# A change to a kernel

A Trainium2 kernel in Tile. Each change is traced through the code before it is run; then its result is given, and at the end why.

## The inputs

The reference program's inputs, by name, type and shape:

~~~text
x: float32 [4096, 64]
adj: float32 [4096, 4096]
L0_gnn_W: float32 [128, 64]
L0_gnn_b: float32 [64]
L1_gnn_r: float32 [1]
L1_gnn_w_att: float32 [128, 1]
L1_gnn_b_att: float32 [1]
L2_gnn_weight: float32 [64, 64]
L2_gnn_bias: float32 [64]
L3_gnn_att_w: float32 [128, 1]
L3_gnn_att_b: float32 [1]
~~~

## The kernel

This version passes the check below. Parts that the changes do not touch are left out, as marked.

~~~python
from contextlib import ExitStack
import numpy as np
import concourse.bass as bass
import concourse.tile as tile
from concourse import mybir
from concourse.masks import make_identity
from concourse._compat import with_exitstack
F32 = mybir.dt.float32
F16 = mybir.dt.float16
I32 = mybir.dt.int32
BF16 = mybir.dt.bfloat16
AF = mybir.ActivationFunctionType
ALU = mybir.AluOpType
AX = mybir.AxisListType
PSUM = bass.MemoryType.PSUM
P = 128
N = 4096
D = 64
NB = N // P
W = 512
NS = N // W
SB = W // P
GB = 4
NG = NB // GB
JG = 2
WW = 1024
NW = N // WW
WB = WW // P
TOP = 1.0 - 2.0**-23
QTOP = 1.0 - 2.0**-22
SMALL = 0.01
SHIFT = 5.0 / 6.0
SERIES0 = -0.2 * (SMALL + SHIFT) ** 2
EXP2 = 2.0**23
CUBE = 0.40763857229728
ROOT = 1.3933509672239
OFF = 0.044942809516658
HIGH = 1.3261200051291
Z_TOP = 0.0655
UNIT = 2.0**16
MEAN_TOP = 1e-10
LN2 = 0.6931471805599453
OFF_EDGE = 255.0
CUT = 27.0
SUP = 512.0
SUP_TOP = 120.0
# ... lines 47 to 62 left out
):
    nc = tc.nc
    V = nc.vector
    const = ctx.enter_context(tc.tile_pool(name="const", bufs=1))
    ident = const.tile([P, P], F32, name="ident")
    make_identity(nc, ident)
    w0_sb = const.tile([2 * D, D], F32, name="w0_sb")
    w2_sb = const.tile([D, D], F32, name="w2_sb")
    given = const.tile([1, 2 * D + 3], F32, name="given")
    given_b = const.tile([P, 2 * D + 3], F32, name="given_b")
# ... lines 73 to 75 left out
    one_row = const.tile([1, P], F32, name="one_row")
# ... lines 77 to 80 left out
    c1, c3 = const.tile([P, 1], F32, name="c1"), const.tile([P, 1], F32, name="c3")
    ident16 = const.tile([P, P], F16, name="ident16")
    def load_adj(s, g):
        a = apool.tile([P, GB, W], F32, name="adj_sb")
        cols = slice(s % 2 * W, s % 2 * W + W)
        nc.sync.dma_start(a, adj[s // 2, :, g * GB : (g + 1) * GB, cols])
        return a
    def wide(v):
        return v[:, :, None].to_broadcast([P, NB, D])
    def along(v):
        return v[:, None, :].to_broadcast([P, NB, D])
    def num(pool, name, n=NB):
        return pool.tile([P, n], F32, name=name)
    def rows(pool, name, bufs=None):
        return pool.tile([P, NB, D], F32, name=name, **({"bufs": bufs} if bufs else {}))
    def dot(pool, dst, a, b):
        t = rows(pool, "dot_t")
        V.tensor_mul(t, a, b)
        V.tensor_reduce(dst, t, AX.X, ALU.add)
    def sqrt(pool, src, least, name):
        n = src.shape[1]
        a = num(pool, "sqrt_a", n)
        V.tensor_scalar(a, src, least, None, ALU.max)
        s = num(pool, name, n)
        nc.scalar.activation(s, a, AF.Sqrt)
        r = num(pool, "sqrt_r", n)
        V.reciprocal(r, s)
        V.tensor_mul(r, r, a)
        V.tensor_add(s, s, r)
        V.tensor_scalar(s, s, 0.5, None, ALU.mult)
        return s
# ... lines 112 to 142 left out
    def to_rows(sb, ps, acc, n, s, dst):
        a = sb.tile([n, W], F32, name="acc_sb")
        nc.scalar.copy(a, acc)
        t = ps.tile([P, SB, n], F32, name="acc_t")
        for k in range(SB):
            nc.tensor.transpose(t[:, k, :], a[:, k * P : (k + 1) * P], ident[:n, :n])
        V.tensor_copy(dst[:, s * SB : (s + 1) * SB, :], t)
    def to_columns(ps, src, n, dst):
        for s in range(NS):
            t = ps.tile([n, W], F32, name="col_t")
            for k in range(SB):
                nc.tensor.transpose(t[:, k * P : (k + 1) * P], src[:, s * SB + k, :], ident)
            nc.any.tensor_copy(dst[:, s * W : (s + 1) * W], t)
    def layer0(x):
        with ExitStack() as st:
            keep = st.enter_context(tc.tile_pool(name="l0_keep", bufs=1))
            agg = keep.tile([P, NB, D + 1], F32, name="agg")
            with ExitStack() as lp:
                sb = lp.enter_context(tc.tile_pool(name="l0_sb", bufs=2))
                ps = lp.enter_context(tc.tile_pool(name="l0_ps", bufs=2, space=PSUM))
                xe = keep.tile([P, NB, D + 1], F32, name="xe")
                V.tensor_copy(xe[:, :, :D], x)
                V.memset(xe[:, :, D : D + 1], 1.0)
                for s in range(NS):
                    acc = ps.tile([D + 1, W], F32, name="acc")
                    for g in range(NG):
                        a = load_adj(s, g)
                        for k in range(GB):
# ... lines 171 to 173 left out
                            )
                    to_rows(sb, ps, acc, D + 1, s, agg)
            row = st.enter_context(tc.tile_pool(name="l0_row", bufs=1))
            ps = st.enter_context(tc.tile_pool(name="l0_ps2", bufs=2, space=PSUM))
# ... lines 178 to 180 left out
            cat = row.tile([P, NB, 2 * D], F32, name="cat")
# ... lines 182 to 185 left out
            cat_t = row.tile([2 * D, N], F32, name="cat_t")
            to_columns(ps, cat, 2 * D, cat_t)
            z = rows(row, "z")
            for s in range(NS):
                zp = ps.tile([P, SB, D], F32, name="zp")
                for k in range(SB):
                    b = s * SB + k
                    nc.tensor.matmul(
                        zp[:, k, :], cat_t[:, b * P : (b + 1) * P], w0_sb, start=True, stop=True
                    )
                V.tensor_add(
# ... lines 197 to 255 left out
    def hyperbolic(x, att, b_att, c, lname, first):
        least = 1e-15 if first else 1e-30
        with ExitStack() as st:
            keep = st.enter_context(tc.tile_pool(name=lname + "_keep", bufs=1))
# ... lines 260 to 274 left out
            xe = keep.tile([P, NB, D + 1], F32, name="xe")
            acc_rows = keep.tile([P, NB, D + 1], F32, name="acc_rows")
            with ExitStack() as lp:
                loop = lp.enter_context(tc.tile_pool(name=lname + "_loop", bufs=1))
                src = loop.tile([D + 2, N], F32, name="src")
                to_den = loop.tile([D + 2, N], F32, name="to_den")
                to_d2 = loop.tile([D + 2, N], F32, name="to_d2")
                left_b = loop.tile([P, N], F32, name="left_b")
                with ExitStack() as pre:
                    row = pre.enter_context(tc.tile_pool(name=lname + "_pre", bufs=1))
                    ps = pre.enter_context(tc.tile_pool(name=lname + "_pps", bufs=2, space=PSUM))
# ... lines 286 to 301 left out
                    for s in range(NS):
                        t = ps.tile([P, W], F32, name="left_t")
# ... lines 304 to 313 left out
                    e = row.tile([P, NB, D + 2], F32, name="ext", bufs=3)
# ... lines 315 to 318 left out
                    e1 = row.tile([P, NB, D + 2], F32, name="ext", bufs=3)
# ... lines 320 to 323 left out
                    e2 = row.tile([P, NB, D + 2], F32, name="ext", bufs=3)
# ... lines 325 to 328 left out
                sb = lp.enter_context(tc.tile_pool(name=lname + "_sb", bufs=2))
                ps = lp.enter_context(tc.tile_pool(name=lname + "_ps", bufs=2, space=PSUM))
                ps1 = lp.enter_context(tc.tile_pool(name=lname + "_ps1", bufs=1, space=PSUM))
                def pairs(acc, s, jb, sig, table, last):
                    cols = slice(s * W, (s + 1) * W)
                    shape = [P, JG, W]
                    d2 = ps.tile(shape, F32, name="d2")
                    den = sb.tile(shape, F32, name="den")
                    for k in range(JG):
                        lhs = src[:, (jb + k) * P : (jb + k + 1) * P]
                        dp = ps.tile([P, W], F32, name="dp")
                        nc.tensor.matmul(dp, lhs, to_den[:, cols], start=True, stop=True)
                        V.tensor_scalar(
                            den[:, k, :], dp, clip[:, jb + k : jb + k + 1], None, ALU.max
                        )
                        nc.tensor.matmul(d2[:, k, :], lhs, to_d2[:, cols], start=True, stop=True)
                    r0 = sb.tile(shape, F32, name="r0")
                    with tc.issue_after(table.ins):
# ... lines 347 to 353 left out
                    rt = sb.tile(shape, F32, name="rt")
                    V.tensor_scalar(rt, q, 1e18, qleast, ALU.min, ALU.max)
                    qc = sb.tile(shape, F32, name="qc")
# ... lines 357 to 361 left out
                    f = sb.tile(shape, F32, name="f")
# ... lines 363 to 379 left out
                for s in range(NS):
                    acc = ps1.tile([D + 1, W], F32, name="acc")
                    for g in range(NG):
                        a = load_adj(s, g)
                        sig = sb.tile([P, GB, W], F32, name="sig")
                        with ExitStack() as behind:
                            for ins in last:
                                behind.enter_context(tc.issue_after(ins.ins))
                            last = [
                                nc.scalar.activation(
# ... lines 390 to 394 left out
                        nc.gpsimd.tensor_mul(sig, sig, a)
                        with ExitStack() as behind:
                            for ins in last:
                                behind.enter_context(tc.issue_after(ins.ins))
                            table = nc.scalar.preload_act_table_set("natural_log_exp_and_others")
                        last = []
                        for k in range(0, GB, JG):
                            pairs(acc, s, g * GB + k, sig[:, k : k + JG, :], table, last)
                    to_rows(sb, ps1, acc, D + 1, s, acc_rows)
            row = st.enter_context(tc.tile_pool(name=lname + "_post", bufs=1))
            sum_x, sum_1 = acc_rows[:, :, :D], acc_rows[:, :, D]
# ... lines 406 to 415 left out
    def layer2(x):
        with ExitStack() as st:
            keep = st.enter_context(tc.tile_pool(name="l2_keep", bufs=1))
            acc_rows = keep.tile([P, NB, D], F32, name="acc_rows")
            support = keep.tile([P, NB, D], F32, name="support")
            ones = keep.tile([P, P], BF16, name="ones")
            nc.gpsimd.memset(ones, -EXP2)
            later = keep.tile([P, P], BF16, name="later")
            nc.gpsimd.affine_select(
                out=later, in_=ones, compare_op=ALU.is_gt, fill=0.0, base=0,
                pattern=[[-1, P]], channel_multiplier=1,
            )
            with ExitStack() as pre:
                row = pre.enter_context(tc.tile_pool(name="l2_pre", bufs=1))
                ps = pre.enter_context(tc.tile_pool(name="l2_pps", bufs=2, space=PSUM))
                x_t = row.tile([D, N], F32, name="x_t")
                to_columns(ps, x, D, x_t)
                for s in range(NS):
                    t = ps.tile([P, SB, D], F32, name="sup_t")
                    for k in range(SB):
                        b = s * SB + k
                        nc.tensor.matmul(
                            t[:, k, :], x_t[:, b * P : (b + 1) * P], w2_sb, start=True, stop=True
                        )
                    V.tensor_copy(support[:, s * SB : (s + 1) * SB, :], t)
            with ExitStack() as lp:
                sb = lp.enter_context(tc.tile_pool(name="l2_sb", bufs=2))
                ps = lp.enter_context(tc.tile_pool(name="l2_ps", bufs=2, space=PSUM))
                ps1 = lp.enter_context(tc.tile_pool(name="l2_ps1", bufs=1, space=PSUM))
                for s in range(NS):
                    acc = ps.tile([D, W], F32, name="acc")
                    behind = None
                    for g in reversed(range(NG)):
                        a = load_adj(s, g)
                        m = sb.tile([P, GB, W], BF16, name="m")
                        V.tensor_scalar(m, a, 0.0, None, ALU.not_equal)
                        for k in reversed(range(0, GB, JG)):
                            shape = [P, JG, W]
                            e = ps.tile(shape, F32, name="e")
                            for i in reversed(range(JG)):
                                mk = m[:, k + i, :]
                                last = behind is None
                                nc.tensor.matmul(e[:, i, :], later, mk, start=True, stop=last)
                                if not last:
                                    nc.tensor.matmul(
                                        e[:, i, :], ones, behind, start=False, stop=True
                                    )
                                so_far = sb.tile([P, W], BF16, name="behind", bufs=4)
                                if last:
                                    nc.gpsimd.tensor_copy(so_far, mk)
                                else:
                                    nc.gpsimd.tensor_add(so_far, behind, mk)
                                behind = so_far
                            bits = sb.tile(shape, I32, name="bits")
                            V.tensor_scalar(
                                bits, e, -127.0 * EXP2, 127.0 * EXP2, ALU.max, ALU.add
                            )
                            w = sb.tile(shape, F32, name="w")
# ... lines 474 to 477 left out
                            for i in reversed(range(JG)):
# ... lines 479 to 482 left out
                                )
                    to_rows(sb, ps1, acc, D, s, acc_rows)
            row = st.enter_context(tc.tile_pool(name="l2_row", bufs=1))
            V.tensor_add(acc_rows, acc_rows, along(b2_sb))
            V.tensor_add(acc_rows, acc_rows, x)
            return layernorm(row, acc_rows)
    def stream(fits):
        with ExitStack() as st:
            def pool(name, bufs=1, **kw):
                return st.enter_context(tc.tile_pool(name=name, bufs=bufs, **kw))
# ... lines 493 to 498 left out
            GROUPS = tuple(reversed(range(NW)))
            BLOCKS = tuple(reversed(range(NB)))
            FIXED = {mybir.EngineType.PE, mybir.EngineType.Activation}
            ROW_ENGINES = FIXED | {mybir.EngineType.DVE}
            queues, place, done, held = ([], []), [0, 0], set(), []
            pairs_last, seen, anchored = {}, [0], [False]
            def mark(rows):
                traced = nc.cur_bb.bb.instructions
                for i in traced[seen[0] :]:
                    if i.engine not in ROW_ENGINES:
                        continue
                    if not rows:
                        pairs_last[i.engine] = i
                    elif anchored[0] and i.engine in pairs_last:
                        tc.add_manual_dep(
                            i, pairs_last[i.engine].name,
                            mybir.DependencyInfo(
                                mybir.DependencyClass.NoSync, mybir.DependencyReason.DATA
                            ),
                            reason="row work behind the pairs",
                        )
                seen[0] = len(traced)
            def tick(n):
                for _ in range(n):
                    place[1] += 1
                    mark(False)
                    for queue in queues:
                        while queue and queue[0][1] <= place[1]:
                            wait = next(queue[0][0], None)
                            if wait is None:
                                queue.pop(0)
                                continue
                            queue[0][1] = place[1] + wait
                            if wait:
                                break
                    mark(True)
            def later(steps, second=False, wait=0):
                queues[second].append([steps, place[1] + wait])
            def in_turn(tag, *parts):
                for part in parts:
                    yield from (part or ())
                done.add(tag)
            def need(tag):
                while tag not in done:
                    assert queues[0] or queues[1], tag
                    tick(1)
            def soon():
                return 0 if place[0] in (0, 2) else 1
            def after(small):
                each = {0: 1.6, 2: 6.0}.get(place[0])
                return 1 if each is None else 1 + int(small / each)
            def near():
                return 3 if place[0] == 0 else 1
            def pool_done(small, large=0):
                return 2 + int(small * 0.2 + large * 0.9)
            def take(dtype, *shape):
                held.append(1)
                return aux.tile(list(shape), dtype, name="aux")
            def free():
                while held:
                    yield 1
            layers_x = {}
            def x_of(layer):
                if layer not in layers_x:
                    layers_x[layer] = xs.tile([P, NB, D], F32, name="x")
                return layers_x[layer]
            def blocks(s):
                return slice(s * WB, (s + 1) * WB)
            def load(s, g):
                a = loads.tile([P, 2, WW], F32, name="edges")
                nc.sync.dma_start(a, adj[s, :, 2 * g : 2 * g + 2, :])
                return a, a.rearrange("p b i -> p (b i)").bitcast(BF16)[:, 1::2]
            def grp(name, bufs=None):
                kw = {"bufs": bufs} if bufs else {}
                return row.tile([P, WB, D], F32, name=name, **kw)
            def nums(name, n=WB):
                return row.tile([P, n], F32, name=name)
            def over(v):
                return v[:, :, None].to_broadcast([P, v.shape[1], D])
            def rsqrt(a, name):
                n = a.shape[1]
                r, t = nums(name, n), nums("rs_t", n)
                V.tensor_scalar(
                    r.bitcast(I32), a.bitcast(I32), -0.5, float(0x5F3759DF), ALU.mult, ALU.add
                )
                for _ in range(3):
                    V.tensor_mul(t, r, r)
                    V.scalar_tensor_tensor(t, t, -0.5, a, ALU.mult, ALU.mult)
                    V.scalar_tensor_tensor(r, t, 1.5, r, ALU.add, ALU.mult)
                return r
            class Small:
                def __init__(self, on_pool):
                    self.on_pool = on_pool
                    eng = nc.gpsimd if on_pool else V
                    self.ts, self.mul = eng.tensor_scalar, eng.tensor_mul
                    self.add, self.sub = eng.tensor_add, eng.tensor_sub
                def stt(self, out, in0, scalar, in1, op0, op1):
                    if not self.on_pool:
                        V.scalar_tensor_tensor(out, in0, scalar, in1, op0, op1)
                        return
                    t = nums("pool_t")
                    nc.gpsimd.tensor_scalar(t, in0, scalar, None, op0)
                    nc.gpsimd.tensor_tensor(out, t, in1, op1)
                def wait(self, small, large=0):
                    return pool_done(small, large) if self.on_pool else soon()
                def rsqrt(self, a, name, small):
                    r, t = nums(name), nums("rs_t")
                    if self.on_pool:
                        yield self.wait(small)
                    V.tensor_scalar(
                        r.bitcast(I32), a.bitcast(I32), -0.5, float(0x5F3759DF),
# ... lines 610 to 621 left out
            hi_lo = keep.tile([P, N], F16, name="hi_lo")
            lo_hi = keep.tile([P, N], F16, name="lo_hi")
            src = keep.tile([D + 10, N], F16, name="src")
            dst = keep.tile([D + 10, N], F16, name="dst")
            xe = keep.tile([P, NB, D], F32, name="xe")
            x2, cx2, b, rb = (num(keep, n) for n in ("x2", "cx2", "b", "rb"))
            left, right = num(keep, "left"), num(keep, "right")
            halves = keep.tile([P, NB, 2 * D], F16, name="halves")
            good = keep.tile([P, 2, NW], F32, name="good")
            odd = keep.tile([P, NW * NB // 2], F32, name="odd")
            two_i = keep.tile([P, P], BF16, name="two_i")
# ... lines 633 to 635 left out
            centre = keep.tile([P, 2, D + 1], F32, name="centre")
# ... lines 637 to 643 left out
            ys = keep.tile([P, WB, 3 * D + 10], F16, name="ys")
            yd = keep.tile([P, WB, D + 10], F16, name="yd")
# ... lines 646 to 654 left out
            def att_rows(w_att, name):
                t = row.tile([1, 2, 2, D], F32, name=name + "_row")
                src = w_att.rearrange("(u d) o -> o u d", u=2)
                nc.scalar.dma_start(t, src[:, :, None, :].to_broadcast([1, 2, 2, D]))
                return t
            def att_columns(rows_of, name):
                t = aux.tile([P, 2], F32, name="aux")
                for u in range(2):
                    nc.tensor.matmul(
                        t[:, u : u + 1], rows_of[:, u].rearrange("p k d -> p (k d)"),
                        one_row[:, :1], start=True, stop=True,
                    )
                w = row.tile([P, 2], F32, name="att_w")
                V.tensor_copy(w, t)
                parts = keep.tile([P, 7], BF16, name=name)
# ... lines 670 to 674 left out
                return parts
            def check(s, g, a, junk):
                n = s * (NB // 2) + g
                V.scalar_tensor_tensor(
                    junk, a, 0.0, a, ALU.not_equal, ALU.not_equal, accum_out=odd[:, n : n + 1]
                )
            def curved(c, name, least):
# ... lines 682 to 696 left out
                return c, c2, sc, rsc, of_y, root, short, by_root, by_short
            def norm_rows(layer, s, v, x2_to):
                m, v2, sq = nums("n_m"), nums("n_v2"), grp("sq")
                V.tensor_reduce(m, v, AX.X, ALU.add)
# ... lines 701 to 710 left out
                yield soon()
                V.tensor_mul(x_of(layer)[:, blocks(s), :], v, over(r))
                V.tensor_mul(x2_to, r, r)
                V.tensor_mul(x2_to, x2_to, v2)
                yield soon()
            def prepare(layer, s, att, b_att, curve, least, good, small):
                c, c2, sc, rsc, of_y, root, short = curve[:7]
                at, cols = blocks(s), slice(s * WW, (s + 1) * WW)
                xg, bg, rbg = x_of(layer)[:, at, :], b[:, at], rb[:, at]
                V.tensor_scalar(cx2[:, at], x2[:, at], c, None, ALU.mult)
                V.tensor_scalar(bg, cx2[:, at], -1.0, 1.0, ALU.mult, ALU.add)
# ... lines 722 to 726 left out
                def second():
# ... lines 728 to 730 left out
                    hl = row.tile([P, WB, 2], F16, name="hl")
# ... lines 732 to 764 left out
                    ):
                        n = rows_of.shape[2]
                        yield from free()
                        turned = take(F16, P, WW)
                        for k in range(WB):
                            nc.tensor.transpose(
# ... lines 771 to 780 left out
                    for k in range(WB):
                        nc.tensor.matmul(
                            p[:, k, :], hi_lo[:, s * WW + k * P : s * WW + (k + 1) * P], att,
                            start=True, stop=True,
                        )
                    f = nums("f")
# ... lines 787 to 790 left out
                    lr, own = row.tile([P, WB, 2], F32, name="lr"), nums("own")
# ... lines 792 to 805 left out
                    if s == GROUPS[0]:
                        yield from spread_left(s)
                    done.add((layer, s))
                    V.tensor_mul(own, own, own)
                    V.tensor_mul(g, rbg, rbg)
# ... lines 811 to 815 left out
                    yield 1
                later(second(), True, after(small))
                yield 1
            left_bs = {}
            def in_order(one, behind):
                tc.add_manual_dep(
                    one, behind.name,
                    mybir.DependencyInfo(
                        mybir.DependencyClass.NoSync, mybir.DependencyReason.DATA
                    ),
                    reason="order of issue",
                )
            def spread_left(s):
                left_bs[s] = lefts.tile([P, WW], F32, name="left_b")
# ... lines 830 to 843 left out
            def attend(layer, s, rate, then):
                left_b = left_bs[s]
                acc = ps.tile([P, W], F32, name="acc")
                lag = []
                def add_up(g, t, behind=None):
                    for k in (1, 0):
                        j = 2 * g + k
                        for h in range(2):
                            it = nc.tensor.matmul(
                                acc[h * D : (h + 1) * D, :], xe[:, j, :],
                                t[:, k, h * W : (h + 1) * W],
                                start=j == BLOCKS[0], stop=j == BLOCKS[-1],
                            )
                            if behind is not None:
                                in_order(it.ins, behind.ins)
                for g in reversed(range(NB // 2)):
                    _, edge = load(s, g)
                    need((layer, 2 * g // WB))
                    if g == 4 and then is not None:
                        later(in_turn((layer, then, "left"), spread_left(then)), True)
                    for k in (1, 0):
                        j = 2 * g + k
                        of = slice(j * P, (j + 1) * P)
                        zp = z_tile()
                        for h in range(2):
                            half = zp[:, h * W : (h + 1) * W]
                            to = slice(s * WW + h * W, s * WW + (h + 1) * W)
                            at = k * WW + h * W
                            nc.tensor.matmul(
                                half, two_i, edge[:, at : at + W], start=True, stop=False
                            )
                            nc.tensor.matmul(
                                half, hi_lo[:, of], lo_hi[:, to], start=False, stop=False
                            )
                            last = nc.tensor.matmul(
                                half, src[:, of], dst[:, to], start=False, stop=True
                            )
                        if k == 1:
                            if len(lag) == 2:
                                add_up(*lag.pop(0), last)
                            sq = sb.tile([P, 2, WW], F32, name="sq")
                            t = sb.tile([P, 2, WW], F32, name="t")
                        sig = sb.tile([P, WW], F32, name="sig", bufs=3)
                        nc.scalar.activation(
                            sig, left_b, AF.Sigmoid, bias=right[:, j : j + 1]
                        )
                        nc.scalar.activation(
                            sq[:, k], zp, AF.Square, bias=turn, scale=-1.0 / UNIT
                        )
                        V.scalar_tensor_tensor(t[:, k], zp, 0.0, sig, ALU.max, ALU.mult)
                        tick(rate)
                    V.scalar_tensor_tensor(t, sq, HIGH**2, t, ALU.add, ALU.mult)
                    lag.append((g, t))
                    tick(rate)
                for args in lag:
                    add_up(*args)
                sums = row.tile([P, W], F32, name="sums", bufs=2)
                nc.scalar.copy(sums, acc)
                return sums
            def to_rows_of(sums):
                t = take(F32, P, SB, 2, D)
                for k in range(SB):
                    nc.tensor.transpose(t[:, k], sums[:, k * P : (k + 1) * P], ident)
                return t.rearrange("p k h f -> p h k f")
            def move(layer, s, sums, curve):
                c, c2, sc, rsc, of_y, root, short, by_root, by_short = curve
                least = 1e-15 if layer == 1 else 1e-30
                at = blocks(s)
                xg, x2g = x_of(layer)[:, at, :], x2[:, at]
                k, d, uu = nums("k"), nums("d"), nums("uu")
                w, sq = grp("w_att"), grp("sq")
                all_u = row.tile([P, WB, D + 1], F32, name="u_1")
                u, sum_1 = all_u[:, :, :D], all_u[:, :, D]
                for part in range(2):
                    yield from free()
                    t = take(F32, P, 2, 2, D + 1)
                    for i in range(2):
                        cols = slice((2 * part + i) * P, (2 * part + i + 1) * P)
                        nc.tensor.matmul(t[:, i], sums[:, cols], centre, start=True, stop=True)
                    yield near()
                    nc.scalar.copy(
# ... lines 925 to 930 left out
                G = Small(s != GROUPS[-1])
# ... lines 932 to 945 left out
                G.sub(xt, d, kx)
                if not G.on_pool:
                    yield soon()
                r = yield from G.rsqrt(t2, "r_t2", 10)
                fac, lam = (1e-15, 1e15) if layer == 1 else (2e15, 0.5e-15)
                un, r_un = nums("un"), nums("r_un")
                G.stt(un, t2, root, r, ALU.mult, ALU.mult)
# ... lines 953 to 987 left out
                G.ts(t, w2, least, None, ALU.max)
                if not G.on_pool:
                    yield soon()
                n = yield from G.rsqrt(t, "n", 12)
# ... lines 992 to 1004 left out
                E = nc.gpsimd if G.on_pool else V
# ... lines 1006 to 1008 left out
                yield soon()
                E.tensor_add(x_of(layer + 1)[:, at, :], u, w)
                yield pool_done(15, 3) if G.on_pool else after(72)
            def linear(layer, s, weights, finish):
                for h in range(2):
                    xt = row.tile([D, W], F32, name="x_t")
                    yield from free()
                    t = take(F32, P, W)
                    for k in range(SB):
                        nc.tensor.transpose(
                            t[:D, k * P : (k + 1) * P],
                            x_of(layer)[:, s * WB + h * SB + k, :], ident,
                        )
                    yield near()
# ... lines 1023 to 1027 left out
                    for k in range(SB):
                        nc.tensor.matmul(
                            t[:, k, :], xt[:, k * P : (k + 1) * P], weights, start=True, stop=True
                        )
                    yield near()
# ... lines 1033 to 1035 left out
            def supports(at, t):
                nc.scalar.activation(halves[:, at, :D], t, AF.Copy, scale=SUP)
                V.scalar_tensor_tensor(
                    halves[:, at, D:], t, SUP, halves[:, at, :D], ALU.mult, ALU.subtract
                )
            enter = keep.tile([P, P], BF16, name="enter")
            pass_by = keep.tile([P, P], BF16, name="pass_by")
            edge_of = keep.tile([P, P], BF16, name="edge_of")
# ... lines 1044 to 1055 left out
            with ExitStack() as lp:
                own = lp.enter_context(tc.tile_pool(name="m0_own", bufs=1))
                sb = lp.enter_context(tc.tile_pool(name="m0_sb", bufs=2))
                ps = lp.enter_context(tc.tile_pool(name="m0_ps", bufs=6, space=PSUM))
                first = own.tile([P, NB, 2 * D], BF16, name="first")
                third = own.tile([P, NB, D + 1], BF16, name="third")
                xw = own.tile([P, NB, D], F32, name="xw")
                sum_w = own.tile([P, D + 1], F32, name="sum_w")
                count_w = own.tile([D + 1, D + 1], F32, name="count_w")
                ident_b = own.tile([P, P], BF16, name="ident_b")
                def parts_of(s):
                    at, rest = blocks(s), grp("u")
                    nc.sync.dma_start(x0[:, at, :], x_in[:, at, :])
                    V.tensor_copy(first[:, at, :D], x0[:, at, :])
                    V.tensor_sub(rest, x0[:, at, :], first[:, at, :D])
                    V.tensor_copy(first[:, at, D:], rest)
                    V.tensor_sub(third[:, at, :D], rest, first[:, at, D:])
                def constants():
                    t = aux.tile([P, 2 * D + 3], F32, name="aux")
                    nc.tensor.matmul(t, one_row, given, start=True, stop=True)
                    V.tensor_copy(given_b, t)
                    V.tensor_mul(c1, r_sb, r_sb)
# ... lines 1078 to 1094 left out
                def own_part(at, t):
                    V.tensor_add(xw[:, at, :], t, b0_sb[:, None, :].to_broadcast([P, SB, D]))
                def end_0(s, tops):
                    z = grp("z0")
                    for h, (top, low) in enumerate(tops):
                        yield from free()
                        t = take(F32, P, SB, P)
                        for k in range(SB):
                            cols = slice(k * P, (k + 1) * P)
                            to = t[:, k, : D + 1]
                            nc.tensor.matmul(to, top[:, cols], sum_w, start=True, stop=False)
                            nc.tensor.matmul(to, low[:, cols], count_w, start=False, stop=True)
                        at = slice(s * WB + h * SB, s * WB + (h + 1) * SB)
                        d = nums("deg", SB)
# ... lines 1109 to 1130 left out
                with tc.manual_schedule(engines=FIXED):
                    for s in GROUPS:
                        sums = [ps.tile([P, W], F32, name="acc") for _ in range(2)]
                        counts = [ps.tile([P, W], F32, name="acc") for _ in range(2)]
                        parts = ((first, sums, P), (third, counts, D + 1))
                        for g in reversed(range(NB // 2)):
                            a, edge = load(s, g)
                            if s == GROUPS[0] and 2 * g % WB == WB - 2 and g > WB // 2:
                                parts_of(2 * g // WB - 1)
                            if g % 2 == 0:
                                check(s, g, a, own.tile([P, 2, WW], BF16, name="junk"))
                            for k in (1, 0):
                                j = 2 * g + k
                                for lhs, accs, m in parts:
                                    for h in range(2):
                                        at = k * WW + h * W
                                        nc.tensor.matmul(
                                            accs[h][:m], lhs[:, j, :], edge[:, at : at + W],
# ... lines 1149 to 1154 left out
                                            nc.tensor.matmul(
                                                accs[h][:m, k * P : (k + 1) * P],
                                                lhs[:, s * WB + h * SB + k, :], ident_b,
                                                start=False, stop=False,
                                            )
                            if s == GROUPS[0] and g == NB // 2 - 3:
                                curve1, curve3, att1, att3 = constants()
                                nc.scalar.dma_start(w2_sb, w2)
                                later(in_turn((0, s), linear(0, s, w0_sb[:D, :], own_part)))
                            tick(4)
                        need((0, s))
                        tops = []
                        for h in range(2):
                            top = sb.tile([P, W], F32, name="top")
                            nc.scalar.copy(top, sums[h])
                            low = sb.tile([D + 1, W], F32, name="low")
                            nc.scalar.copy(low, counts[h][: D + 1])
                            tops.append((top, low))
                        later(end_0(s, tops))
                        if s > 0:
                            own_of = linear(0, s - 1, w0_sb[:D, :], own_part)
                            later(in_turn((0, s - 1), own_of))
            place[0] = 1
            sb = pool("p_sb", 2)
            ps = pool("p_ps", 1, space=PSUM)
            def z_tile():
                return ps.tile([P, WW], F32, name="z", bufs=3)
            def attention(layer, curve, rates, behind):
                need((layer, GROUPS[0]))
                for n, s in enumerate(GROUPS):
                    if n:
                        need((layer, s, "left"))
                    anchored[0] = n > 0
                    then = GROUPS[n + 1] if n + 1 < NW else None
                    sums = attend(layer, s, rates[n], then)
                    move_s = move(layer, s, sums, curve)
                    if n:
                        later(in_turn((layer + 1, s + 1), behind(s + 1)), True, 9)
                    later(move_s)
                    if n + 1 == NW:
                        later(in_turn((layer + 1, s), behind(s)))
                anchored[0] = False
            attention(1, curve1, (2, 1, 1, 1), lambda s: linear(2, s, w2_sb, supports))
            place[0] = 2
            def end_2(s, sums):
                z = grp("z0")
                yield 1
                yield from free()
                t = to_rows_of(sums)
                yield 1
                V.scalar_tensor_tensor(
                    z.rearrange("p (h k) f -> p h k f", h=2)[:, 0], t[:, 0], 2.0**CUT / SUP,
                    b2_sb[:, None, :].to_broadcast([P, SB, D]), ALU.mult, ALU.add,
                )
                V.scalar_tensor_tensor(
                    z.rearrange("p (h k) f -> p h k f", h=2)[:, 1], t[:, 1], 2.0**CUT / SUP,
                    b2_sb[:, None, :].to_broadcast([P, SB, D]), ALU.mult, ALU.add,
                )
                held.pop()
                yield 1
                V.tensor_add(z, z, x_of(2)[:, blocks(s), :])
                yield 1
                yield from norm_rows(3, s, z, x2[:, blocks(s)])
                yield from prepare(3, s, att3, batt3_sb, curve3, 1e-30, good[:, 1], 40)
            def wide_pass(two):
                zs = [z_tile() for _ in two]
                both = z_tile()
                accs = [both[:, :W], both[:, W:]]
                behind, lag = [None, None], []
                for g in reversed(range(NB // 2)):
                    edges = [load_2(s, g) for s in two]
                    need((2, 2 * g // WB))
                    for k in (1, 0):
                        j = 2 * g + k
                        w = sb.tile([P, 2, WW], F32, name="sq").bitcast(BF16)[:, :, :WW]
                        for i, edge in enumerate(edges):
                            here = edge[:, k * WW : (k + 1) * WW]
                            count(zs[i], behind[i], here, j, WW)
                            behind[i] = here
                            weights_of(zs[i], WW, w[:, i])
                            if i == 1:
                                for of, acc in enumerate(accs if lag else ()):
                                    add_up(acc, *lag[of])
                                lag = [(j, w[:, n, :W], w[:, n, W:]) for n in range(2)]
                            if two[0] != GROUPS[0] or j < BLOCKS[4]:
                                tick(1)
                for of, acc in enumerate(accs):
                    add_up(acc, *lag[of])
                return accs
            def narrow_pass(s):
                zs = [z_tile() for _ in range(2)]
                acc = ps.tile([P, W], F32, name="acc")
                behind, lag = [None, None], []
                for g in reversed(range(NB // 2)):
                    edge = load_2(s, g)
                    for k in (1, 0):
                        j = 2 * g + k
                        w = sb.tile([P, 2, WW], F32, name="sq").bitcast(BF16)[:, 0, :WW]
                        for h in range(2):
                            here = edge[:, k * WW + h * W : k * WW + (h + 1) * W]
                            count(zs[h], behind[h], here, j, W)
                            behind[h] = here
                            weights_of(zs[h], W, w[:, h * W : (h + 1) * W])
                        if lag:
                            add_up(acc, *lag.pop(0))
                        lag.append((j, w[:, :W], w[:, W:]))
                        tick(1)
                add_up(acc, *lag.pop(0))
                return [acc]
            def load_2(s, g):
                a, edge = load(s, g)
                if g % 2 == 1:
                    junk = sb.tile([P, 2, WW], F32, name="t").bitcast(BF16)
                    check(s, g, a, junk[:, 0, :].rearrange("p (b i) -> p b i", b=2))
                return edge
            def count(z, behind, here, j, n):
                for lhs, rhs in ((pass_by, behind), (enter, here)):
                    for h in range(0, n, W):
                        if rhs is not None:
                            nc.tensor.matmul(
                                z[:, h : h + W], lhs, rhs[:, h : h + W],
                                start=j == BLOCKS[0], stop=True, skip_group_check=True,
                            )
            def weights_of(z, n, w):
                nc.scalar.activation(w, z[:, :n], AF.Exp, bias=at_edge, scale=-LN2)
            def add_up(acc, j, *ws):
                for part in range(2):
                    for h, w in enumerate(ws):
                        nc.tensor.matmul(
                            acc[h * D : (h + 1) * D, :],
                            halves[:, j, part * D : (part + 1) * D], w,
                            start=j == BLOCKS[0] and part == 0,
                            stop=j == BLOCKS[-1] and part == 1,
                        )
            with tc.manual_schedule(engines=FIXED):
                for some in (GROUPS[:2], GROUPS[2:3], GROUPS[3:]):
                    accs = wide_pass(some) if len(some) == 2 else narrow_pass(some[0])
                    for s, acc in zip(some, accs):
                        sums = row.tile([P, W], F32, name="sums", bufs=2)
                        nc.scalar.copy(sums, acc)
                        later(end_2(s, sums))
            place[0] = 3
            def store(s):
                nc.scalar.dma_start(out[:, blocks(s), :], x_of(4)[:, blocks(s), :])
                yield 1
            attention(3, curve3, (4, 1, 1, 1), store)
            V.tensor_reduce(fits, odd, AX.X, ALU.add)
            V.tensor_scalar(fits, fits, 0.0, None, ALU.is_equal)
# ... lines 1303 to 1306 left out
            sq = row.tile([P, D], F32, name="w_sq")
            V.memset(sq, 0.0)
            V.tensor_mul(sq[:D], w2_sb, w2_sb)
            ones = row.tile([P, 1], F32, name="w_ones")
            V.memset(ones, 1.0)
            into = aux.tile([D, 1], F32, name="aux")
            nc.tensor.matmul(into, sq, ones, start=True, stop=True)
            V.memset(g, 0.0)
            V.tensor_copy(g[:D], into)
# ... lines 1316 to 1318 left out
    def start():
        x = rows(xpool, "x_sb")
        nc.scalar.dma_start(x, x_in)
        return x
    fits = const.tile([P, 1], F32, name="fits")
    stream(fits)
    n_fit = const.tile([1, 1], I32, name="n_fit")
    with tc.tile_pool(name="fit_ps", bufs=1, space=PSUM) as ps:
        t = ps.tile([1, P], F32, name="fit_t")
# ... lines 1328 to 1331 left out
    with tc.If(fit < P):
        with ExitStack() as st:
            xpool = st.enter_context(tc.tile_pool(name="xpool", bufs=2))
            apool = st.enter_context(tc.tile_pool(name="apool", bufs=3))
            atts = st.enter_context(tc.tile_pool(name="atts", bufs=1))
            att1_sb, att3_sb = (
                atts.tile([P, 2 * D], F32, name=name) for name in ("att1_sb", "att3_sb")
# ... lines 1339 to 1342 left out
            x = layer0(start())
            x = hyperbolic(x, att1_sb, batt1_sb, c1, "l1", True)
            x = layer2(x)
            x = hyperbolic(x, att3_sb, batt3_sb, c3, "l3", False)
            nc.sync.dma_start(out, x)
_INS = [
# ... lines 1349 to 1351 left out
def kernel(**inputs):
# ... lines 1353 to 1356 left out
    host["x"] = host["x"].reshape(NB, P, D).transpose(1, 0, 2)
    host["adj"] = host["adj"].reshape(NW, WW, NB, P).transpose(0, 3, 2, 1)
    nc = _bacc.Bacc("TRN2", target_bir_lowering=False, num_devices=1)
    arrays, args = {}, []
    for name in _INS:
        a = _np.ascontiguousarray(host[name])
        arrays[f"in_{name}_dram"] = a
        args.append(
            nc.dram_tensor(
# ... lines 1366 to 1368 left out
    args.append(nc.dram_tensor("out_dram", (P, NB, D), F32, kind="ExternalOutput").ap())
# ... lines 1370 to 1374 left out
~~~

## The check

Each version is built for the chip and then run in the instruction-level simulator with its race detector on. The run must end, and the outputs must be finite and agree with the reference within bounds. A version can fail by a data race, a semaphore race, a deadlock, NaN or inf, wrong values, a read of memory that it has not written, or a refusal by the build. The simulator fills memory that was never written with NaN and refuses most reads of bytes that still belong to an earlier tile. Tile gives a tile its slot at its first write; tiles of one tag take their slots in the order in which the code first writes them, while other ready work may be reordered; a deadlock over slots is found when the kernel is built. The race detector takes semaphore waits and drains, with what follows from them, as order. Queue order serves between TensorE's matmuls and transposes, except in the row-tile case below; on another engine it does not order a compute instruction's write after an earlier compute instruction's read, whatever the distance. It also counts as data races, when nothing orders them, two engines on one PSUM bank and 32-partition quadrant, reads included; two matmuls from different row tiles of one tiling mode into one bank and quadrant; and two Pool instructions in which different Q7 cores both read or both write the same 16 partitions, the cores being counted from each operand's start partition. A wait on an engine's compute instruction covers its earlier compute instructions. Most reads of SBUF or PSUM bytes last written under another tensor's name are refused, padding included.

## Change 1, to the kernel above

~~~diff
--- before.py
+++ after.py
@@ -538,6 +538,9 @@
                 for part in parts:
                     yield from (part or ())
                 done.add(tag)
+            def there(tag):
+                while tag not in done:
+                    yield 1
             def need(tag):
                 while tag not in done:
                     assert queues[0] or queues[1], tag
@@ -550,7 +553,7 @@
             def near():
                 return 3 if place[0] == 0 else 1
             def pool_done(small, large=0):
-                return 2 + int(small * 0.2 + large * 0.9)
+                return 2 + int(small * 0.33 + large)
             def take(dtype, *shape):
                 held.append(1)
                 return aux.tile(list(shape), dtype, name="aux")
@@ -882,7 +885,7 @@
                             if len(lag) == 2:
                                 add_up(*lag.pop(0), last)
                             sq = sb.tile([P, 2, WW], F32, name="sq")
-                            t = sb.tile([P, 2, WW], F32, name="t")
+                            t = sb.tile([P, 2, WW], F32, name="t", bufs=3)
                         sig = sb.tile([P, WW], F32, name="sig", bufs=3)
                         nc.scalar.activation(
                             sig, left_b, AF.Sigmoid, bias=right[:, j : j + 1]
@@ -1187,9 +1190,12 @@
                     anchored[0] = n > 0
                     then = GROUPS[n + 1] if n + 1 < NW else None
                     sums = attend(layer, s, rates[n], then)
-                    move_s = move(layer, s, sums, curve)
+                    move_s = in_turn((layer, s, "moved"), move(layer, s, sums, curve))
                     if n:
-                        later(in_turn((layer + 1, s + 1), behind(s + 1)), True, 9)
+                        later(
+                            in_turn((layer + 1, s + 1), there((layer, s + 1, "moved")), behind(s + 1)),
+                            True, 9,
+                        )
                     later(move_s)
                     if n + 1 == NW:
                         later(in_turn((layer + 1, s), behind(s)))
@@ -1264,7 +1270,7 @@
             def load_2(s, g):
                 a, edge = load(s, g)
                 if g % 2 == 1:
-                    junk = sb.tile([P, 2, WW], F32, name="t").bitcast(BF16)
+                    junk = sb.tile([P, 2, WW], F32, name="t", bufs=3).bitcast(BF16)
                     check(s, g, a, junk[:, 0, :].rearrange("p (b i) -> p b i", b=2))
                 return edge
             def count(z, behind, here, j, n):
~~~

### Trace

1. The diff, hunk by hunk.
 - `there(tag)` is a new generator that yields 1 until the tag is in `done`. It touches no memory.
 - `pool_done` returns `2 + int(small * 0.33 + large)`. It changes tick counts only.
 - `attend`: tag "t" in `sb`, shape [P, 2, WW] F32, goes to `bufs=3`.
 - `attention`: `move_s` is wrapped with tag `(layer, s, "moved")`, and the second-queue item gets `there((layer, s + 1, "moved"))` in front of `behind(s + 1)`.
 - `load_2`: the "t" tile used as junk also gets `bufs=3`.

2. Python mechanics of `there`. `in_turn` runs `yield from (part or ())`, and a generator object is truthy. The tag is built when `there(...)` is called, so the later change of `s` does not matter. GROUPS is (3, 2, 1, 0), so at n=1, s=2 the tag is (layer, 3, "moved"). The item that adds it was given to `later(move_s)` at n=0. At n=3 the tag is (layer, 1, "moved"), queued at n=2. Each tag therefore has a producer already queued. Tags include the layer, so layer 1's do not satisfy layer 3's.

3. Can `tick` spin? Its inner loop leaves on `if wait: break`, and `there` yields 1, so each tick polls once. When the tag is present, the generator falls through into `behind` within the same step. The loop ends on every call.

4. Can the two queues wait on each other? Queue 1's head waits for "moved". Queue 0 holds the moves in order 3, 2, 1, 0. The waits printed in `move` are counted yields and `free()`, which waits for `held` to empty. The question is whether the gated item could hold a `held` entry. It stands before `linear`, whose `take` comes later, and earlier queue 1 items were popped before it became head. A token can therefore belong only to the move itself or to an item that is running, and each such item goes on to its pop. `held.pop()` for `move` and `linear` is in omitted lines that this diff leaves alone. `need` ticks both queues, so queue 0 advances. No cycle shows.

5. `need((layer, s, "left"))`. At n=1 `attend` pushes `spread_left` for group 1 at g=4, and after it `linear(2, 3)` is pushed behind the gate. During n=2 the item for group 0's left is pushed behind that gated item. `need` before n=3 may then run extra ticks until move 3 and `linear(2, 3)` are through. These ticks trace row work with no pair work between. The result is a bubble, and `left_bs[0]` still exists before `attend` reads it. The suspicion of a missing key closes on the `need` line.

6. Timings. `pool_done(15, 3)` was 2 + int(5.7) = 7 and is now 2 + int(7.95) = 9. `wait(10)` goes from 4 to 5. `attend` at rate 1 has 16 trips of 3 ticks, or 48. The old code began `linear` 9 ticks after that whether or not the move had finished. A longer move could then have its `E.tensor_add(x_of(layer + 1)...)` traced after the transposes that read it. The added gate excludes this: `done.add(tag)` runs only after the last step of `move`, which follows that write. `store` reads `x_of(4)` behind the same gate.

7. The last group. At n=3 `linear(2, 1)` is gated in queue 1, while move 0 and `linear(2, 0)` are in queue 0. Once move 1 ends, queue 0 starts move 0 and queue 1 starts `linear(2, 1)` in that tick or the next. Could the two `linear` runs collide on the single-slot "x_t"? `linear(2, 1)` has two short halves, while `linear(2, 0)` waits for all of move 0, with its two centre parts and a long chain. If place is already 2, `soon()` is 0 and move 0 shortens, but its end `after(72)` gives 1 + 12 = 13 ticks. With interleaving around `free()`, overlap is unlikely. Some lines of `linear` and `move` are left out, so the exact tick is not computable. Should they overlap, "x_t" is written and consumed inside one half, and ordering by Tile's tracked accesses keeps the data right; a slot cycle would need a tight interleaving.

8. "sums" has `bufs=2`. The tiles of layer 1 are 3, 2, 1, 0 in slots a, b, a, b. The copy for group 0 needs move 2 to have read its sums. With D as the length of a move, move 2 starts at D after attend 3 ends, and that copy comes after at least 3·48 = 144 ticks. The centre matmuls that read `sums` come first in a move. Moreover, `need((1, 0, "left"))` waits behind the gate on move 3, so move 2 has begun by then. The copy for group 1 needs only move 3's first reads. In layer 2, the next copies come after `need((2, 0))`, by which point move 0 has been traced whole. Both slots are free in time.

9. `wide_pass` lies in `manual_schedule(engines=FIXED)`, so PE and Activation keep trace order. Delayed work of moves 1 and 0 is traced there after its producers. `need((2, 2 * g // WB))` precedes the reads of `halves` in each group: g=15..12 for group 3, down to g=3..0 for group 0. PE may stall on Pool work, but that Pool work depends on nothing traced later.

10. Later reuse. `x2`, `cx2`, `b` and `rb` are rewritten by `end_2`'s `norm_rows` and `prepare`, which stand in queue 0 behind move 0. A late move of layer 1 therefore still reads layer 1 values. `x_of(3)` is first written there as well, after all reads of `x_of(1)`.

11. End of the kernel. Store 1 of layer 3 is gated on move 1, and store 0 is behind move 0 in queue 0. Any drain waiting for group 0's tag finds the earlier stores traced, since "moved" for group 1 precedes the start of move 0. The drain itself is in omitted lines.

12. "t" with three slots. `lag` holds two tiles, and the oldest is popped into `add_up` before the new tile's first write. With two slots the V write waited on those matmuls; with three the wait goes back one tile further. Tile makes that wait through the slot release. Both printed tiles of the tag ask for 3, with equal size. The operands are unchanged: V writes F32 in SBUF, PE reads it, and `check` writes junk in BF16. All bytes read from `t` are written by both `V.scalar_tensor_tensor(t[:, k] ...)` calls, k=1 then 0.

13. Space. Growth is 2·1024·4 = 8192 bytes per partition, in the pool phase after `m0_own` has closed. The main pool goes from sq 16 + t 16 + sig 12 = 44 KiB to 52 KiB. Printed `keep` tiles come to roughly 55 KiB. The Trainium skill's page on SBUF gives about 208 KiB usable. The depths of `loads`, `xs`, `lefts` and many row tiles are in omitted lines, so the total cannot be formed. A refusal remains possible but nothing printed shows it.

14. Weighing. No certain fault was found. The riskiest new access is `linear` transposing `x_of(2)` after slower Pool work, and it is closed by `there((layer, s + 1, "moved"))` with `done.add(tag)`. The remaining risks are 8 KiB of SBUF, then a slot cycle from shifted row work. The forecast is a pass.

Verdict before the run: it passes the check (chance of passing: 80 in 100).

### Result

The version passed the check. It also gave the right result on a Trainium2 chip.

## Why change 1 passed

A near version read memory that it had not written, or went out of bounds:

~~~text
RuntimeError: Attempt to read data for sbuf tensor x_8041 (id: 1255) accessed memory that's uninitialized
~~~

From that version to this one:

~~~diff
--- before.py
+++ after.py
@@ -539,4 +539,7 @@
                     yield from (part or ())
                 done.add(tag)
+            def there(tag):
+                while tag not in done:
+                    yield 1
             def need(tag):
                 while tag not in done:
@@ -1188,7 +1191,10 @@
                     then = GROUPS[n + 1] if n + 1 < NW else None
                     sums = attend(layer, s, rates[n], then)
-                    move_s = move(layer, s, sums, curve)
+                    move_s = in_turn((layer, s, "moved"), move(layer, s, sums, curve))
                     if n:
-                        later(in_turn((layer + 1, s + 1), behind(s + 1)), True, 9)
+                        later(
+                            in_turn((layer + 1, s + 1), there((layer, s + 1, "moved")), behind(s + 1)),
+                            True, 9,
+                        )
                     later(move_s)
                     if n + 1 == NW:
~~~

The weak point is trace order between two queues. `move` for a group ends with `E.tensor_add(x_of(layer + 1)[:, at, :], u, w)` in queue 0, while `behind(s + 1)` reads that block from queue 1 (`linear` transposes it, `store` copies it out). Tile orders a read only behind writes already traced, so a read traced first finds bytes that no one has written.

In the near version only a count held the two apart. The move of group 3 has the 48 ticks of the next `attend` at rate 1 plus the wait of 9, so 57, before its reader may start. `pool_done` there is already the slower one, which stretches Pool moves: the wait of `G.rsqrt(t2, "r_t2", 10)`, ahead of the write, is 5 instead of 4, and the closing `pool_done(15, 3)`, which holds back the next move in the queue, is 9 instead of 7. Its message, an uninitialized read of SBUF tensor `x_8041`, fits that. Likely the reader was `store` on `x_of(4)`; the message does not name the pair.

The passing version differs only in `there` and the "moved" tag. `done.add(tag)` in `in_turn` runs after the last step of `move`, hence after the write is traced, and `there((layer, s + 1, "moved"))` holds the reader until then, whatever the length. Each tag's producer is queued before its waiter. The kernel before the change had no gate either, but it had the shorter `pool_done` waits, and it passed. The rule comes from the code and the message.

The trace in hindsight. The forecast was right. Step 6 decided it: it compared 48 ticks plus 9 with a longer move and closed the case on `done.add(tag)`. Step 8 has one loose phrase: "move 2 starts at D after attend 3 ends". `later(move_s)` for group 2 follows its `attend`, so the start is the later of D and 48 ticks; the finding on `sums` stands. Steps 4, 7, 11 and 13 leaned on left-out lines of `move` and `linear`, an unprinted drain and unprinted pool depths. The pass settles that the build finds room for the extra 8192 bytes and finds no slot cycle, and that the shifted row work gives right values in the simulator and on the chip.

To carry over. When a change lengthens the waits of work spread over several trace-time queues, check whether each cross-queue reader is held by a tag set after the write is traced, or only by a tick count that the longer work can outlast.
